# A change to a kernel

A Trainium2 kernel in raw Bass. Each change is traced through the code before it is run; then its result is given, and at the end why.

## The kernel

This version passes the check below. Lines that stand in the diff are not repeated here, as marked.

~~~python
from contextlib import ExitStack
import concourse.bass as bass
from concourse import mybir
F32 = mybir.dt.float32
F32R = mybir.dt.float32r
ALU = mybir.AluOpType
ACT = mybir.ActivationFunctionType
AX_X = mybir.AxisListType.X
P = 128
HEADS = 16
EPS = 1e-8
CLAMP = 256.0
DMA = 16
def build(nc, xT, condT, wT, affT, aff_b, lin_b, block_ones, token_mask, head_diag, dim_eye, outT):
    F, NT = xT.shape
    SD, B = condT.shape
    HD = F // HEADS
    KB = F // P
    SB = SD // P
    HR = P // HD
    T = 256
    N = NT // T
    PER_BATCH = NT // B // T
    TB = T // HR
    TG = P // HEADS
    NG = T // TG
    GJ = NG // HR
    NC = HEADS + HD
    SU = NG // GJ
# ... lines 30 to 35 stand in the diff
    L0, K, O = range(3)
    assert HR == 4 and TG == 8 and GJ * NC <= 512 and NG * HEADS == 512 and W == 2 * GJ
    xT_v = xT.rearrange("(k p) t -> p k t", p=P)
    outT_v = outT.rearrange("(k p) t -> p k t", p=P)
    with ExitStack() as ctx:
        def sb(name, shape, dt=F32):
            return ctx.enter_context(nc.sbuf_tensor(name, [P] + shape, dt))
        def ps(name, shape):
            return ctx.enter_context(nc.psum_tensor(name, [P] + shape, F32))
        def sem(name):
            return ctx.enter_context(nc.semaphore(name))
        w_hi = [sb(f"w_hi{l}", [KB, F], F32R) for l in range(3)]
        w_lo = [sb(f"w_lo{l}", [KB, F], F32R) for l in range(3)]
        style = [sb(f"style{l}", [KB, B]) for l in range(3)]
        style_sq = [sb(f"style_sq{l}", [KB, B]) for l in range(3)]
        demod = [sb(f"demod{l}", [KB, B]) for l in range(3)]
        norm = [sb(f"norm{l}", [KB, B]) for l in range(3)]
        affb_sb = [sb(f"affb{l}", [KB]) for l in range(3)]
        bias_sb = [sb(f"bias{l}", [KB]) for l in range(3)]
        cond_sb = sb("cond", [SB, B])
        ones_f = sb("ones_f", [P])
        ones_r = sb("ones_r", [P], F32R)
        tok_mask = sb("tok_mask", [TG])
# ... lines 59 to 68 stand in the diff
        mx = sb("mx", [NG])
        mx_hi, mx_lo = sb("mx_hi", [NG], F32R), sb("mx_lo", [NG], F32R)
        md_hi, md_lo = sb("md_hi", [NG, HEADS], F32R), sb("md_lo", [NG, HEADS], F32R)
        ex = sb("ex", [NG, HEADS])
        ex_hi, ex_lo = sb("ex_hi", [NG, HEADS], F32R), sb("ex_lo", [NG, HEADS], F32R)
        rcp = sb("rcp", [NG, HEADS])
        err = sb("err", [NG, HEADS])
        prob = sb("prob", [NG, HEADS])
# ... lines 77 to 103 stand in the diff
        a_xhi, v_xlo = sem("a_xhi"), sem("v_xlo")
        v_clip, v_x1 = sem("v_clip"), sem("v_x1")
        a_x1hi, v_x1lo = sem("a_x1hi"), sem("v_x1lo")
        a_krhs = sem("a_krhs")
        pe_s, a_sv = sem("pe_s"), sem("a_sv")
        v_max, v_mhi, v_mlo, v_diag = sem("v_max"), sem("v_mhi"), sem("v_mlo"), sem("v_diag")
        pe_c, v_sub, a_exp = sem("pe_c"), sem("v_sub"), sem("a_exp")
        v_ehi, v_elo, pe_d = sem("v_ehi"), sem("v_elo"), sem("pe_d")
        a_ln, a_rcp, v_err, v_rcp = sem("a_ln"), sem("a_rcp"), sem("v_err"), sem("v_rcp")
        v_prob, v_pbd = sem("v_prob"), sem("v_pbd")
        pe_pv, a_y, v_yr = sem("pe_pv"), sem("a_y"), sem("v_yr")
        a_yhi, v_ylo = sem("a_yhi"), sem("v_ylo")
        v_out = sem("v_out")
        def pe_steps(i):
            def blocks(l, c):
                return [("lin", l, c, m) for m in range(KB)] if 0 <= c < N else []
# ... lines 120 to 129 stand in the diff
                    block_no[step[1:]] = len(block_no)
        def done(l, c, m):
            return block_no[(l, c, m)] + 1
        block = ctx.enter_context(nc.Block())
        @block.sync
        def _(sp):
            def load_x(c):
# ... lines 137 to 154 stand in the diff
                c = i - 1
                if 0 <= c < N:
                    if c == 0:
                        sp.wait_ge(g_zero, 1)
# ... lines 159 to 168 stand in the diff
            for b in range(2):
# ... lines 170 to 215 stand in the diff
                pe.wait_ge(ld_kbd, DMA * HR * (c + 1))
                if c == 0:
                    pe.wait_ge(v_eye, 1)
                for j in range(SU):
                    if SU * c + j >= 2:
                        pe.wait_ge(a_sv, SU * c + j - 1)
                    for q in range(GJ):
                        for u in range(2):
                            g = j * W + 2 * q + u
                            mm = pe.matmul(s_ps[64 * u:64 * u + 64, j % 2, q * NC:(q + 1) * NC],
                                           k_bd[:, :, g], k_rhs[:, :, g], start=True, stop=True)
                    mm.then_inc(pe_s, 1)
            def over_token(c, ready, hi, lo, raised):
                pe.wait_ge(ready, c + 1)
                for r in (hi, lo):
                    mm = pe.matmul(cd_ps[:, :], ones_r[:, :], r[:, :, :].rearrange("p g h -> p (g h)"),
                                   start=(r is hi), stop=(r is lo))
                mm.then_inc(raised, 1)
            def pv(c):
                pe.wait_ge(v_pbd, c + 1)
                if c == 0:
                    pe.wait_ge(v_norm, 3)
                for q in range(GJ):
                    if q % PB == 0 and c:
                        pe.wait_ge(a_y, NPB * (c - 1) + q // PB + 1)
                    for j in range(HR):
                        grp = j * GJ + q
                        mm = pe.matmul(y_ps[HD * j:HD * (j + 1), q // PB, (q % PB) * P:(q % PB + 1) * P],
                                       sv_sb[:, c % 2, grp, HEADS:NC],
# ... lines 245 to 257 stand in the diff
                    elif step[0] == "scores":
                        scores(step[1])
                    elif step[0] == "max":
                        if step[1] == 0:
                            pe.wait_ge(a_ones, 1)
                        else:
                            pe.wait_ge(v_err, step[1])
                        over_token(step[1], v_diag, md_hi, md_lo, pe_c)
                    else:
                        over_token(step[1], v_elo, ex_hi, ex_lo, pe_d)
        @block.scalar
        def _(act):
            def evacuate(l, c, m, out):
                act.wait_ge(pe_lin, done(l, c, m))
                b = c // PER_BATCH
                src = lin_ps[:, block_no[(l, c, m)] % NLB, 0:T]
                if l == O:
# ... lines 275 to 317 stand in the diff
                act.wait_ge(a_ln, c + 1)
                act.activation(rcp[:], rcp[:], ACT.Exp, scale=-1.0).then_inc(a_rcp, 1)
            def x1_hi_of(c, h):
# ... lines 321 to 335 stand in the diff
                               ACT.Copy).then_inc(a_sv, 1)
            def evacuate_y(c, k):
                if c and k == 0:
                    act.wait_ge(v_yr, c)
                act.wait_ge(pe_pv, NPB * c + k + 1)
                act.activation(y_sb[:, :, :, k * 2 * PB:(k + 1) * 2 * PB].rearrange("p h b w -> p w b h"),
                               y_ps[:, k, :].rearrange("p (w b h) -> p w b h", b=HR, h=HEADS),
                               ACT.Copy).then_inc(a_y, 1)
            def exponentials(c):
# ... lines 345 to 416 stand in the diff
            def demod_of(l):
                dve.wait_ge(pe_norm, l + 1)
                dve.tensor_scalar(norm[l][:], y_ps[:, 1, l * KB * B:(l + 1) * KB * B]
# ... lines 420 to 440 stand in the diff
                        v = dve.tensor_copy(yr_sb[HD * hr:HD * (hr + 1), :, j * TB:(j + 1) * TB],
                                            y_v[HD * j:HD * (j + 1), hr::HR, :])
# ... lines 443 to 449 stand in the diff
                dve.tensor_tensor(x1h, x1h, x_sb[:, c % 2, h * half:(h + 1) * half], ALU.add).then_inc(v_x1, 1)
            def maxima(c):
                dve.wait_ge(a_sv, SU * (c + 1))
                dve.tensor_reduce(out=mx[:], in_=sv_sb[:, c % 2, :, 0:HEADS], axis=AX_X,
                                  op=ALU.max).then_inc(v_max, 1)
                dve.wait_ge(v_max, c + 1)
                dve.tensor_copy(mx_hi[:], mx[:]).then_inc(v_mhi, 1)
                dve.wait_ge(v_mhi, c + 1)
                dve.tensor_tensor(mx_lo[:], mx[:], mx_hi[:], ALU.subtract).then_inc(v_mlo, 1)
                dve.wait_ge(v_mlo, c + 1)
                for src, dst in ((mx_hi, md_hi), (mx_lo, md_lo)):
                    v = dve.tensor_tensor(dst[:], src[:].unsqueeze(2).to_broadcast([P, NG, HEADS]),
                                          diag[:].unsqueeze(1).to_broadcast([P, NG, HEADS]), ALU.mult)
                v.then_inc(v_diag, 1)
# ... lines 464 to 470 stand in the diff
                dve.tensor_tensor(err[:], rcp[:], cd_ps[:, :].rearrange("p (g h) -> p g h", h=HEADS),
                                  ALU.mult).then_inc(v_err, 1)
                dve.wait_ge(v_err, c + 1)
                dve.scalar_tensor_tensor(out=rcp[:], in0=err[:], scalar=2.0, in1=rcp[:],
                                         op0=ALU.subtract, op1=ALU.mult).then_inc(v_rcp, 1)
                dve.wait_ge(v_rcp, c + 1)
                dve.scalar_tensor_tensor(out=prob[:], in0=rcp[:], scalar=-1.0, in1=ex[:],
                                         op0=ALU.mult, op1=ALU.mult).then_inc(v_prob, 1)
            def spread_probabilities(c):
                dve.wait_ge(v_prob, c + 1)
                dve.wait_ge(pe_pv, NPB * c)
                for t in range(TG):
                    v = dve.tensor_scalar(p_bd[:, :, t, :], prob[:], tok_mask[:, t:t + 1], None, ALU.mult)
                v.then_inc(v_pbd, 1)
            def subtract_maxima(c):
                dve.wait_ge(pe_c, c + 1)
                dve.tensor_tensor(ex[:], sv_sb[:, c % 2, :, 0:HEADS],
                                  cd_ps[:, :].rearrange("p (g h) -> p g h", h=HEADS),
                                  ALU.subtract).then_inc(v_sub, 1)
            def split_exponentials(c):
                dve.wait_ge(a_exp, c + 1)
# ... lines 492 to 537 stand in the diff
def kernel(**inputs):
    import numpy as np
    import concourse.bacc as bacc
    from concourse.bass_utils import run_bass_kernel_spmd
    x = np.asarray(inputs["x"])
    B, L, F = x.shape
    part = np.arange(P)
    cols = lambda v: np.ascontiguousarray(np.asarray(v).reshape(F // P, P).T)
    turned = lambda a: np.ascontiguousarray(np.asarray(a).T)
    arrays = {"xT": turned(x.reshape(B * L, F)), "condT": turned(inputs["cond_512"])}
    for l, (w, aw, ab, b) in enumerate(_LAYERS):
        arrays[f"wT{l}"], arrays[f"affT{l}"] = turned(inputs[w]), turned(inputs[aw])
        arrays[f"aff_b{l}"], arrays[f"lin_b{l}"] = cols(inputs[ab]), cols(inputs[b])
    HD = F // HEADS
    arrays["block_ones"] = (part[:, None] // HEADS == part[None, :] // HEADS).astype(np.float32)
    arrays["token_mask"] = (part[:, None] // HEADS == np.arange(P // HEADS)[None, :]).astype(np.float32)
    arrays["head_diag"] = (part[:, None] % HEADS == np.arange(HEADS)[None, :]).astype(np.float32)
    arrays["dim_eye"] = (part[:, None] % HD == np.arange(HD)[None, :]).astype(np.float32)
    nc = bacc.Bacc("TRN2", target_bir_lowering=False, num_devices=1)
    d = {n: nc.dram_tensor(n, a.shape, mybir.dt.from_np(a.dtype), kind="ExternalInput").ap() for n, a in arrays.items()}
    outT = nc.dram_tensor("outT", (F, B * L), F32, kind="ExternalOutput").ap()
    three = lambda n: [d[f"{n}{l}"] for l in range(3)]
    build(nc, d["xT"], d["condT"], three("wT"), three("affT"), three("aff_b"), three("lin_b"),
          d["block_ones"], d["token_mask"], d["head_diag"], d["dim_eye"], outT)
    r = run_bass_kernel_spmd(nc, [arrays], core_ids=[0])
    return np.ascontiguousarray(r.results[0]["outT"].T).reshape(B, L, F)
~~~

## The check

Each version is built for the chip and then run in the instruction-level simulator with its race detector on. The run must end, and the outputs must be finite and agree with the reference within bounds. A version can fail by a data race, a semaphore race, a deadlock, NaN or inf, wrong values, a read of memory that it has not written, or a refusal by the build. The simulator fills memory that was never written with NaN and refuses most reads of bytes that still belong to an earlier tile.

## Change 1, to the kernel above

~~~diff
--- before.py
+++ after.py
@@ -30,6 +30,8 @@
     PB = 512 // P
     NPB = GJ // PB
     W = TB // HR
+    DEPTH = 4
+    NX1 = DEPTH + 1
     NLB = 3
     GAIN = (float(SD) ** -0.5, 1.0, 1.0)
     SCALE = float(HD) ** -0.5
@@ -59,10 +61,10 @@
         diag = sb("diag", [HEADS])
         eye = sb("eye", [HD])
         x_sb = sb("x", [2, KB, T])
-        x1_sb = sb("x1", [4, KB, T])
+        x1_sb = sb("x1", [NX1, KB, T])
         x_hi, x_lo = sb("x_hi", [KB, T], F32R), sb("x_lo", [KB, T], F32R)
         x1_hi, x1_lo = sb("x1_hi", [KB, T], F32R), sb("x1_lo", [KB, T], F32R)
-        kx_sb = sb("kx", [KB, T])
+        kx_sb = sb("kx", [2, KB, T])
         k_rhs = sb("k_rhs", [NC, TB])
         k_bd = sb("k_bd", [HR * HEADS, TB])
         sv_sb = sb("sv", [2, NG, NC])
@@ -77,27 +79,28 @@
         p_bd = sb("p_bd", [NG, TG, HEADS])
         y_sb = sb("y", [HEADS, HR, W])
         yr_sb = sb("yr", [KB, T])
-        y_hi, y_lo = sb("y_hi", [KB, T], F32R), sb("y_lo", [KB, T], F32R)
+        y_hi, y_lo = sb("y_hi", [2, KB, T], F32R), sb("y_lo", [2, KB, T], F32R)
         o_sb = sb("o", [2, KB, T])
-        aff_v = [k_rhs[:, :, :].rearrange("p a b -> p (a b)")[:, l * SB * F:(l + 1) * SB * F]
-                 .rearrange("p (s f) -> p s f", s=SB) for l in range(3)]
-        pbd_flat = p_bd[:, :, :, :].rearrange("p a b c -> p (a b c)")
-        w_raw = [pbd_flat[:, 0:KB * F], pbd_flat[:, KB * F:2 * KB * F], sb("w_raw2", [KB * F])[:, :]]
-        w_raw = [w.rearrange("p (k f) -> p k f", k=KB) for w in w_raw]
-        w_sq = sb("w_sq", [KB, F])
+        def halves(t, a, b, n=2):
+            names = [f"d{d}" for d in range(len(t.shape) - 1)]
+            flat = t.rearrange(f"p {' '.join(names)} -> p ({' '.join(names)})")
+            return [flat[:, h * a * b:(h + 1) * a * b].rearrange("p (a b) -> p a b", a=a) for h in range(n)]
+        aff_v = [halves(t, SB, F, 1)[0] for t in (o_sb[:, 0], y_sb[:, :, :, :], yr_sb[:, :, :])]
+        w_raw = halves(p_bd[:, :, :, :], KB, F) + halves(sv_sb[:, :, :, :], KB, F, 1)
+        w_sq = halves(k_bd[:, :, :], KB, F, 1) + halves(x1_sb[:, 1:NX1], KB, F)
         lin_ps = ps("lin_ps", [NLB, 512])
         s_ps = ps("s_ps", [2, 512])
         cd_ps = ps("cd_ps", [512])
         y_ps = ps("y_ps", [NPB, 512])
         ld_const = [sem(f"ld_const{l}") for l in range(3)]
-        ld_small = sem("ld_small")
+        ld_first, ld_small = sem("ld_first"), sem("ld_small")
         ld_x = [sem(f"ld_x{i}") for i in range(2)]
         ld_kbd = sem("ld_kbd")
         st_o = [sem(f"st_o{i}") for i in range(2)]
         g_zero = sem("g_zero")
         v_eye = sem("v_eye")
         pe_style, v_style = sem("pe_style"), sem("v_style")
-        v_ssq, v_wsq = sem("v_ssq"), sem("v_wsq")
+        v_ssq, v_wsq, g_wsq = sem("v_ssq"), sem("v_wsq"), sem("g_wsq")
         pe_norm, v_norm, a_norm, v_demod = sem("pe_norm"), sem("v_norm"), sem("a_norm"), sem("v_demod")
         a_whi, v_wlo, a_ones = sem("a_whi"), sem("v_wlo"), sem("a_ones")
         pe_lin, a_lin = sem("pe_lin"), sem("a_lin")
@@ -120,10 +123,12 @@
             def one(step, c):
                 return [(step, c)] if 0 <= c < N else []
             l0, k, h = blocks(L0, i), blocks(K, i), KB // 2
-            return (l0 + [("setup", K)] * (i == 0) + one("sum", i - 2) + blocks(O, i - 3) + one("scores", i - 1)
-                    + k[:h] + one("pv", i - 2) + k[h:] + one("max", i - 1) + [("setup", O)] * (i == 0))
+            o = blocks(O, i - 4)
+            return (l0[:h] + one("max", i - 2) + l0[h:] + [("setup", K)] * (i == 0) + [("setup", O)] * (i == 1)
+                    + o[:1] + one("sum", i - 2) + o[1:] + k
+                    + one("scores", i - 1) + one("pv", i - 2))
         block_no = {}
-        ITER = N + 3
+        ITER = N + DEPTH
         for i in range(ITER):
             for step in pe_steps(i):
                 if step[0] == "lin":
@@ -137,18 +142,19 @@
                 if c >= 2:
                     sp.wait_ge(v_x1, 2 * (c - 1))
                 sp.dma_start(x_sb[:, c % 2], xT_v[:, :, c * T:(c + 1) * T]).then_inc(ld_x[c % 2], DMA)
-            sp.dma_start(cond_sb[:], condT.rearrange("(s p) b -> p s b", p=P)).then_inc(ld_small, DMA)
-            sp.dma_start(aff_v[0], affT[0].rearrange("(s p) f -> p s f", p=P)).then_inc(ld_small, DMA)
+            def load_affine(l, landed):
+                sp.dma_start(aff_v[l], affT[l].rearrange("(s p) f -> p s f", p=P)).then_inc(landed, DMA)
+                sp.dma_start(affb_sb[l][:], aff_b[l]).then_inc(landed, DMA)
+            sp.dma_start(cond_sb[:], condT.rearrange("(s p) b -> p s b", p=P)).then_inc(ld_first, DMA)
+            load_affine(L0, ld_first)
+            load_x(0)
+            for l in (K, O):
+                sp.dma_start(w_raw[l], wT[l].rearrange("(k p) f -> p k f", p=P)).then_inc(ld_const[l], DMA)
+                load_affine(l, ld_small)
+            for l in range(3):
+                sp.dma_start(bias_sb[l][:], lin_b[l]).then_inc(ld_small, DMA)
             for src, dst in [(block_ones, ones_f), (token_mask, tok_mask), (head_diag, diag), (dim_eye, eye)]:
                 sp.dma_start(dst[:], src).then_inc(ld_small, DMA)
-            for l in range(3):
-                sp.dma_start(affb_sb[l][:], aff_b[l]).then_inc(ld_small, DMA)
-                sp.dma_start(bias_sb[l][:], lin_b[l]).then_inc(ld_small, DMA)
-            for l in (1, 2):
-                sp.dma_start(aff_v[l], affT[l].rearrange("(s p) f -> p s f", p=P)).then_inc(ld_small, DMA)
-            load_x(0)
-            for l in (1, 2):
-                sp.dma_start(w_raw[l], wT[l].rearrange("(k p) f -> p k f", p=P)).then_inc(ld_const[l], DMA)
             for i in range(ITER):
                 if i + 1 < N:
                     load_x(i + 1)
@@ -159,10 +165,10 @@
                     else:
                         sp.wait_ge(pe_s, SU * c)
                     for tb in range(HR):
-                        sp.wait_ge(a_krhs, HR * c + tb + 1)
+                        sp.wait_ge(a_krhs, 2 * (HR * c + tb + 1))
                         sp.dma_start(k_bd[HD * tb:HD * (tb + 1), tb * HEADS:(tb + 1) * HEADS, :],
                                      k_rhs[HD * tb:HD * (tb + 1), 0:HEADS, :]).then_inc(ld_kbd, DMA)
-                c = i - 3
+                c = i - 4
                 if 0 <= c < N:
                     sp.wait_ge(v_out, 2 * (c + 1))
                     sp.dma_start(outT_v[:, :, c * T:(c + 1) * T], o_sb[:, c % 2]).then_inc(st_o[c % 2], DMA)
@@ -170,46 +176,54 @@
                 sp.wait_ge(st_o[b], DMA * len(range(b, N, 2)))
         @block.gpsimd
         def _(pool):
+            for l in (K, O):
+                pool.wait_ge(ld_const[l], DMA)
+                pool.tensor_tensor(w_sq[l], w_raw[l], w_raw[l], ALU.mult).then_inc(g_wsq, 1)
+            pool.wait_ge(pe_norm, 1)
             pool.memset(k_bd[:, :, :], 0.0).then_inc(g_zero, 1)
         @block.tensor
         def _(pe):
-            operands = {L0: (x_hi, x_lo), K: (x1_hi, x1_lo), O: (y_hi, y_lo)}
+            operands = {L0: (x_hi, x_lo), K: (x1_hi, x1_lo)}
             split = {L0: (a_xhi, v_xlo), K: (a_x1hi, v_x1lo), O: (a_yhi, v_ylo)}
             def linear(l, c, m):
                 n = block_no[(l, c, m)]
                 if m == 0:
-                    pe.wait_ge(split[l][0], (c + 1) * (2 if l == K else 1))
-                    pe.wait_ge(split[l][1], (c + 1) * (2 if l == K else 1))
+                    pe.wait_ge(split[l][0], 2 * (c + 1))
+                    pe.wait_ge(split[l][1], 2 * (c + 1))
                     if c == 0:
                         pe.wait_ge(a_whi, l + 1)
                         pe.wait_ge(v_wlo, l + 1)
                 if n >= NLB:
                     pe.wait_ge(a_lin, n - NLB + 1)
-                hi, lo = operands[l]
+                hi, lo = (y_hi[:, c % 2], y_lo[:, c % 2]) if l == O else operands[l]
                 passes = [(k, w, r) for k in range(KB)
                           for w, r in ((w_hi[l], hi), (w_hi[l], lo), (w_lo[l], hi))]
                 for q, (k, w, r) in enumerate(passes):
                     mm = pe.matmul(lin_ps[:, n % NLB, 0:T], w[:, k, m * P:(m + 1) * P], r[:, k, :],
                                    start=(q == 0), stop=(q == len(passes) - 1))
                 mm.then_inc(pe_lin, 1)
-            def styles():
-                pe.wait_ge(ld_small, DMA * SMALL)
-                for l in range(3):
-                    for m in range(KB):
-                        for s in range(SB):
-                            mm = pe.matmul(y_ps[:, 0, (l * KB + m) * B:(l * KB + m + 1) * B],
-                                           aff_v[l][:, s, m * P:(m + 1) * P], cond_sb[:, s, :],
-                                           start=(s == 0), stop=(s == SB - 1))
-                    mm.then_inc(pe_style, 1)
+            def styles(l):
+                pe.wait_ge(ld_first, DMA * FIRST)
+                if l:
+                    pe.wait_ge(ld_small, DMA * SMALL)
+                    pe.wait_ge(v_style, l)
+                for m in range(KB):
+                    for s in range(SB):
+                        mm = pe.matmul(y_ps[:, 0, (l * KB + m) * B:(l * KB + m + 1) * B],
+                                       aff_v[l][:, s, m * P:(m + 1) * P], cond_sb[:, s, :],
+                                       start=(s == 0), stop=(s == SB - 1))
+                mm.then_inc(pe_style, 1)
             def norms(l):
                 pe.wait_ge(v_ssq, l + 1)
-                pe.wait_ge(v_wsq, l + 1)
-                if l:
+                if l == L0:
+                    pe.wait_ge(v_wsq, 1)
+                else:
+                    pe.wait_ge(g_wsq, l)
                     pe.wait_ge(v_norm, l)
                 for m in range(KB):
                     for k in range(KB):
                         mm = pe.matmul(y_ps[:, 1, (l * KB + m) * B:(l * KB + m + 1) * B],
-                                       w_sq[:, k, m * P:(m + 1) * P], style_sq[l][:, k, :],
+                                       w_sq[l][:, k, m * P:(m + 1) * P], style_sq[l][:, k, :],
                                        start=(k == 0), stop=(k == KB - 1))
                 mm.then_inc(pe_norm, 1)
             def scores(c):
@@ -245,13 +259,14 @@
                                        p_bd[:, grp].rearrange("p t h -> p (t h)"), start=True, stop=True)
                     if q % PB == PB - 1:
                         mm.then_inc(pe_pv, 1)
-            styles()
+            styles(L0)
             norms(L0)
             for i in range(ITER):
                 for step in pe_steps(i):
                     if step[0] == "lin":
                         linear(*step[1:])
                     elif step[0] == "setup":
+                        styles(step[1])
                         norms(step[1])
                     elif step[0] == "pv":
                         pv(step[1])
@@ -275,43 +290,49 @@
                     src = src.rearrange("p (j b w) -> p j b w", j=HR, b=HR)
                 act.activation(out, src, ACT.Identity, bias=bias_sb[l][:, m:m + 1],
                                scale=demod[l][:, m, b:b + 1]).then_inc(a_lin, 1)
-            def hi_part(l, c, out, src, k0, k1, raised):
+            def hi_part(l, c, h, out, src, raised):
                 b = c // PER_BATCH
-                for k in range(k0, k1):
+                for k in range(h * KB // 2, (h + 1) * KB // 2):
                     a = act.activation(out[:, k], src[:, k], ACT.Copy, scale=style[l][:, k, b:b + 1])
                 a.then_inc(raised, 1)
-            def x_hi_of(c):
+            def x_hi_of(c, h):
                 act.wait_ge(ld_x[c % 2], DMA * (c // 2 + 1))
                 if c:
                     act.wait_ge(pe_lin, done(L0, c - 1, KB - 1))
-                hi_part(L0, c, x_hi, x_sb[:, c % 2], 0, KB, a_xhi)
+                hi_part(L0, c, h, x_hi, x_sb[:, c % 2], a_xhi)
             def layer_setup(l):
                 act.wait_ge(ld_const[l], DMA)
                 act.activation(w_hi[l][:], w_raw[l], ACT.Copy).then_inc(a_whi, 1)
             def roots(l):
                 act.wait_ge(v_norm, l + 1)
                 act.activation(norm[l][:], norm[l][:], ACT.Sqrt).then_inc(a_norm, 1)
-            def copy_k(c, tb):
-                if tb == 0:
+            def copy_k(c, part):
+                tb, h = part // 2, part % 2
+                if part == 0:
                     act.wait_ge(a_lin, done(K, c, KB - 1))
-                    if c == 0:
-                        act.wait_ge(pe_style, 3)
-                    else:
+                    if c:
                         act.wait_ge(pe_s, SU * c)
-                for hr in range(HR):
+                for hr in range(h * HR // 2, (h + 1) * HR // 2):
                     a = act.activation(k_rhs[HD * tb:HD * (tb + 1), hr:HEADS:HR, :],
-                                       kx_sb[HD * hr:HD * (hr + 1), :, tb * TB:(tb + 1) * TB], ACT.Copy)
+                                       kx_sb[HD * hr:HD * (hr + 1), c % 2, :, tb * TB:(tb + 1) * TB], ACT.Copy)
                 a.then_inc(a_krhs, 1)
             act.dma_start(w_raw[0], wT[0].rearrange("(k p) f -> p k f", p=P)).then_inc(ld_const[0], DMA)
             layer_setup(L0)
             act.wait_ge(v_style, 1)
-            x_hi_of(0)
+            x_hi_of(0, 0)
+            x_hi_of(0, 1)
+            roots(L0)
             layer_setup(K)
-            layer_setup(O)
             act.wait_ge(ld_small, DMA * SMALL)
             act.activation(ones_r[:], ones_f[:], ACT.Copy).then_inc(a_ones, 1)
-            roots(L0)
             act.wait_ge(v_demod, 1)
+            def roots_of_k(_):
+                roots(K)
+                act.wait_ge(v_demod, 2)
+            def roots_of_o(_):
+                layer_setup(O)
+                roots(O)
+                act.wait_ge(v_demod, 3)
             def guess_reciprocal(c):
                 act.wait_ge(pe_d, c + 1)
                 act.activation(rcp[:], cd_ps[:, :].rearrange("p (g h) -> p g h", h=HEADS), ACT.Ln).then_inc(a_ln, 1)
@@ -321,15 +342,18 @@
                 if c and h == 0:
                     act.wait_ge(pe_lin, done(K, c - 1, KB - 1))
                 act.wait_ge(v_x1, 2 * c + h + 1)
-                hi_part(K, c, x1_hi, x1_sb[:, c % 4], h * KB // 2, (h + 1) * KB // 2, a_x1hi)
-            def y_hi_of(c):
+                hi_part(K, c, h, x1_hi, x1_sb[:, c % NX1], a_x1hi)
+            def y_hi_of(c, h):
                 act.wait_ge(v_yr, c + 1)
-                if c:
-                    act.wait_ge(pe_lin, done(O, c - 1, KB - 1))
-                hi_part(O, c, y_hi, yr_sb, 0, KB, a_yhi)
+                if c >= 2:
+                    act.wait_ge(pe_lin, done(O, c - 2, KB - 1))
+                hi_part(O, c, h, y_hi[:, c % 2], yr_sb, a_yhi)
             def evacuate_scores(c, j):
                 if c >= 2 and j == 0:
                     act.wait_ge(pe_pv, NPB * (c - 1))
+                if c == 0 and j == 0:
+                    act.wait_ge(v_wlo, 3)
+                    act.wait_ge(g_wsq, 2)
                 act.wait_ge(pe_s, SU * c + j + 1)
                 act.activation(sv_sb[:, c % 2, j * GJ:(j + 1) * GJ, :],
                                s_ps[:, j % 2, 0:GJ * NC].rearrange("p (g n) -> p g n", n=NC),
@@ -345,72 +369,67 @@
                 act.wait_ge(v_sub, c + 1)
                 act.activation(ex[:], ex[:], ACT.Exp, scale=SCALE).then_inc(a_exp, 1)
             for i in range(ITER):
-                c0, c1, c2, c3 = (i - s if 0 <= i - s < N else None for s in range(4))
-                if c1 is not None:
-                    copy_k(c1, 1)
-                if c0 is not None and c0 >= 4:
-                    act.wait_ge(v_out, 2 * (c0 - 3))
-                for m in range(KB):
-                    if c0 is not None:
-                        evacuate(L0, c0, m, x1_sb[:, c0 % 4, m])
-                    if c3 is not None and m == 0:
-                        y_hi_of(c3)
-                    if c1 is not None and m in (1, 2):
-                        copy_k(c1, m + 1)
-                if c2 is not None:
-                    guess_reciprocal(c2)
+                c0, c1, c2, c3, c4 = range(i, i - 5, -1)
+                if 5 <= i < N:
+                    act.wait_ge(v_out, 2 * (i - 4))
+                if i in (1, 3):
+                    act.wait_ge(pe_norm, 2 if i == 1 else 3)
+                def l0_out(c, m):
+                    evacuate(L0, c, m, x1_sb[:, c % NX1, m])
+                def k_out(c, m):
+                    if m == 0 and c >= 2:
+                        act.wait_ge(a_krhs, 2 * HR * (c - 1))
+                    evacuate(K, c, m, kx_sb[:, c % 2, m])
+                def o_out(c, m):
+                    if m == 0 and c >= 2:
+                        act.wait_ge(st_o[c % 2], DMA * (c // 2))
+                    evacuate(O, c, m, o_sb[:, c % 2, m].rearrange("p (b j w) -> p j b w", b=HR, j=HR))
+                order = [
+                    (c0, l0_out, 0), (c1, copy_k, 2), (c0, l0_out, 1), (c1, copy_k, 3), (c0, l0_out, 2),
+                    (c2, exponentials), (c0, l0_out, 3), (c0, x1_hi_of, 0),
+                    (c4, o_out, 0), (c0, x1_hi_of, 1), (c2, guess_reciprocal), (c4, o_out, 1),
+                    (c1, copy_k, 4), (c4, o_out, 2), (c1, copy_k, 5), (c4, o_out, 3), (c1, copy_k, 6),
+                    (0 - i, roots_of_k), (1 - i if i else -1, roots_of_o),
+                    (c0, k_out, 0), (c1, copy_k, 7), (c0, k_out, 1), (c0, k_out, 2), (c0, k_out, 3),
+                    (i + 1, x_hi_of, 0), (c1, evacuate_scores, 0), (i + 1, x_hi_of, 1),
+                    (c1, evacuate_scores, 1), (c3, y_hi_of, 0), (c1, evacuate_scores, 2), (c3, y_hi_of, 1),
+                    (c1, evacuate_scores, 3), (c2, evacuate_y, 0), (c0, copy_k, 0), (c2, evacuate_y, 1),
+                    (c0, copy_k, 1)]
                 if i == 0:
-                    roots(K)
-                    act.wait_ge(v_demod, 2)
-                if c3 is not None and c3 >= 2:
-                    act.wait_ge(st_o[c3 % 2], DMA * (c3 // 2))
-                for m in range(KB):
-                    if c3 is not None:
-                        evacuate(O, c3, m, o_sb[:, c3 % 2, m].rearrange("p (b j w) -> p j b w", b=HR, j=HR))
-                    if c0 is not None and m < 2:
-                        x1_hi_of(c0, m)
-                for j in range(SU):
-                    if c1 is not None:
-                        evacuate_scores(c1, j)
-                    if i + 1 < N and j == 1:
-                        x_hi_of(i + 1)
-                for m in range(KB):
-                    if c0 is not None:
-                        evacuate(K, c0, m, kx_sb[:, m])
-                    if c2 is not None and m == KB // 2 - 1:
-                        for k in range(NPB):
-                            evacuate_y(c2, k)
-                if i == 0:
-                    roots(O)
-                    act.wait_ge(v_demod, 3)
-                if c0 is not None:
-                    copy_k(c0, 0)
-                if c1 is not None:
-                    exponentials(c1)
+                    at = order.index((c0, k_out, 0))
+                    order[at:at] = [(1, x_hi_of, 0), (1, x_hi_of, 1)]
+                    order = [o for n, o in enumerate(order) if n < at + 2 or o[1] is not x_hi_of]
+                if i >= N:
+                    order = [(c1, copy_k, p) for p in range(2, 2 * HR)] + [
+                        (c2, exponentials), (c4, o_out, 0), (c2, guess_reciprocal), (c4, o_out, 1), (c4, o_out, 2),
+                        (c4, o_out, 3), (c3, y_hi_of, 0), (c3, y_hi_of, 1)] + [
+                        (c1, evacuate_scores, j) for j in range(SU)] + [(c2, evacuate_y, 0), (c2, evacuate_y, 1)]
+                for c, step, *args in order:
+                    if 0 <= c < N:
+                        step(c, *args)
         @block.vector
         def _(dve):
-            def lo_part(l, c, out, src, hi, k0, k1, raised):
+            def lo_part(l, c, h, out, src, hi, made, raised):
                 b = c // PER_BATCH
-                for k in range(k0, k1):
+                dve.wait_ge(made, 2 * c + h + 1)
+                for k in range(h * KB // 2, (h + 1) * KB // 2):
                     v = dve.scalar_tensor_tensor(out=out[:, k], in0=src[:, k], scalar=style[l][:, k, b:b + 1],
                                                  in1=hi[:, k], op0=ALU.mult, op1=ALU.subtract)
                 v.then_inc(raised, 1)
-            def x_lo_of(c):
-                dve.wait_ge(a_xhi, c + 1)
-                lo_part(L0, c, x_lo, x_sb[:, c % 2], x_hi, 0, KB, v_xlo)
+            def x_lo_of(c, h):
+                lo_part(L0, c, h, x_lo, x_sb[:, c % 2], x_hi, a_xhi, v_xlo)
+            def x1_lo_of(c, h):
+                lo_part(K, c, h, x1_lo, x1_sb[:, c % NX1], x1_hi, a_x1hi, v_x1lo)
+            def y_lo_of(c, h):
+                lo_part(O, c, h, y_lo[:, c % 2], yr_sb, y_hi[:, c % 2], a_yhi, v_ylo)
             def style_of(l):
-                dve.wait_ge(pe_style, 3)
+                dve.wait_ge(pe_style, l + 1)
                 dve.scalar_tensor_tensor(
                     out=style[l][:], in0=y_ps[:, 0, l * KB * B:(l + 1) * KB * B].rearrange("p (k b) -> p k b", b=B),
                     scalar=GAIN[l], in1=affb_sb[l][:].unsqueeze(2).to_broadcast([P, KB, B]),
                     op0=ALU.mult, op1=ALU.add).then_inc(v_style, 1)
                 dve.wait_ge(v_style, l + 1)
                 dve.tensor_tensor(style_sq[l][:], style[l][:], style[l][:], ALU.mult).then_inc(v_ssq, 1)
-            def squares(l):
-                dve.wait_ge(ld_const[l], DMA)
-                if l:
-                    dve.wait_ge(pe_norm, l)
-                dve.tensor_tensor(w_sq[:], w_raw[l], w_raw[l], ALU.mult).then_inc(v_wsq, 1)
             def weights_lo(l):
                 dve.wait_ge(a_whi, l + 1)
                 dve.tensor_tensor(w_lo[l][:], w_raw[l], w_hi[l][:], ALU.subtract).then_inc(v_wlo, 1)
@@ -420,21 +439,24 @@
                                   .rearrange("p (k b) -> p k b", b=B), EPS, None, ALU.add).then_inc(v_norm, 1)
                 dve.wait_ge(a_norm, l + 1)
                 dve.reciprocal(demod[l][:], norm[l][:]).then_inc(v_demod, 1)
+            dve.wait_ge(ld_const[L0], DMA)
+            dve.tensor_tensor(w_sq[L0], w_raw[L0], w_raw[L0], ALU.mult).then_inc(v_wsq, 1)
+            dve.wait_ge(ld_first, DMA * FIRST)
+            style_of(L0)
+            weights_lo(L0)
+            x_lo_of(0, 0)
+            x_lo_of(0, 1)
+            demod_of(L0)
+            weights_lo(K)
             dve.wait_ge(ld_small, DMA * SMALL)
-            for l in range(3):
-                style_of(l)
-            squares(L0)
-            weights_lo(L0)
-            x_lo_of(0)
-            demod_of(L0)
-            squares(K)
-            weights_lo(K)
-            dve.wait_ge(v_style, 3)
             dve.tensor_copy(k_rhs[:, HEADS:NC, :], eye[:].unsqueeze(2).to_broadcast([P, HD, TB])).then_inc(v_eye, 1)
-            def copy_y(c, tiles):
+            style_of(K)
+            def copy_y(c, h):
+                tiles = range(h * HR // 2, (h + 1) * HR // 2)
                 dve.wait_ge(a_y, NPB * (c + 1))
                 if c:
-                    dve.wait_ge(a_yhi, c)
+                    dve.wait_ge(a_yhi, 2 * c)
+                    dve.wait_ge(v_ylo, 2 * c)
                 y_v = y_sb[:, :, :, :].rearrange("p h b w -> p h (b w)")
                 for j in tiles:
                     for hr in range(HR):
@@ -443,7 +465,7 @@
                 if HR - 1 in tiles:
                     v.then_inc(v_yr, 1)
             def make_x1(c, h):
-                x1h = x1_sb[:, c % 4, h * half:(h + 1) * half]
+                x1h = x1_sb[:, c % NX1, h * half:(h + 1) * half]
                 dve.wait_ge(a_lin, done(L0, c, (h + 1) * half - 1))
                 dve.tensor_scalar(x1h, x1h, CLAMP, -CLAMP, ALU.min, ALU.max).then_inc(v_clip, 1)
                 dve.wait_ge(v_clip, 2 * c + h + 1)
@@ -464,7 +486,7 @@
             def finish(c, h):
                 oh = o_sb[:, c % 2, h * half:(h + 1) * half]
                 dve.wait_ge(a_lin, done(O, c, (h + 1) * half - 1))
-                dve.tensor_tensor(oh, oh, x1_sb[:, c % 4, h * half:(h + 1) * half], ALU.add).then_inc(v_out, 1)
+                dve.tensor_tensor(oh, oh, x1_sb[:, c % NX1, h * half:(h + 1) * half], ALU.add).then_inc(v_out, 1)
             half = KB // 2
             def refine_reciprocal(c):
                 dve.wait_ge(a_rcp, c + 1)
@@ -492,46 +514,29 @@
                 dve.tensor_copy(ex_hi[:], ex[:]).then_inc(v_ehi, 1)
                 dve.wait_ge(v_ehi, c + 1)
                 dve.tensor_tensor(ex_lo[:], ex[:], ex_hi[:], ALU.subtract).then_inc(v_elo, 1)
+            def demod_of_k(_):
+                demod_of(K)
+            def demod_of_o(_):
+                style_of(O)
+                weights_lo(O)
+                demod_of(O)
             for i in range(ITER):
-                c0, c1, c2, c3 = (i - s if 0 <= i - s < N else None for s in range(4))
-                if c2 is not None:
-                    split_exponentials(c2)
-                if c0 is not None:
-                    make_x1(c0, 0)
-                if c3 is not None:
-                    dve.wait_ge(a_yhi, c3 + 1)
-                    lo_part(O, c3, y_lo, yr_sb, y_hi, 0, KB, v_ylo)
-                if c0 is not None:
-                    make_x1(c0, 1)
-                    if i == 0:
-                        demod_of(K)
-                        squares(O)
-                        weights_lo(O)
-                if c2 is not None:
-                    refine_reciprocal(c2)
-                if c3 is not None:
-                    finish(c3, 0)
-                if c0 is not None:
-                    for h in range(2):
-                        dve.wait_ge(a_x1hi, 2 * c0 + h + 1)
-                        lo_part(K, c0, x1_lo, x1_sb[:, c0 % 4], x1_hi, h * half, (h + 1) * half, v_x1lo)
-                if c3 is not None:
-                    finish(c3, 1)
-                if c2 is not None:
-                    spread_probabilities(c2)
-                if i + 1 < N:
-                    x_lo_of(i + 1)
-                if c1 is not None:
-                    maxima(c1)
-                if i == 0:
-                    demod_of(O)
-                if c2 is not None:
-                    copy_y(c2, range(HR // 2))
-                if c1 is not None:
-                    subtract_maxima(c1)
-                if c2 is not None:
-                    copy_y(c2, range(HR // 2, HR))
-SMALL = 14
+                c0, c1, c2, c3, c4 = range(i, i - 5, -1)
+                order = [
+                    (c2, subtract_maxima), (c0, make_x1, 0), (c2, split_exponentials), (c0, make_x1, 1),
+                    (c3, copy_y, 0), (c0, x1_lo_of, 0), (c0, x1_lo_of, 1),
+                    (0 - i, demod_of_k), (1 - i if i else -1, demod_of_o),
+                    (c2, refine_reciprocal), (c4, finish, 0), (c2, spread_probabilities), (c4, finish, 1),
+                    (c3, copy_y, 1), (i + 1, x_lo_of, 0), (i + 1, x_lo_of, 1),
+                    (c3, y_lo_of, 0), (c3, y_lo_of, 1), (c1, maxima)]
+                if i >= N:
+                    order = [(c2, subtract_maxima), (c2, split_exponentials), (c3, copy_y, 0),
+                             (c2, refine_reciprocal), (c2, spread_probabilities), (c3, copy_y, 1),
+                             (c4, finish, 0), (c4, finish, 1), (c3, y_lo_of, 0), (c3, y_lo_of, 1), (c1, maxima)]
+                for c, step, *args in order:
+                    if 0 <= c < N:
+                        step(c, *args)
+FIRST, SMALL = 3, 11
 _LAYERS = (("L0_cond_weight", "L0_cond_affine_w", "L0_cond_affine_b", "L0_cond_bias"),
            ("L1_cond_k_w", "L1_cond_k_aff_w", "L1_cond_k_aff_b", "L1_cond_k_b"),
            ("L1_cond_o_w", "L1_cond_o_aff_w", "L1_cond_o_aff_b", "L1_cond_o_b"))
~~~

### Trace

1. The hunks, in order.
- `DEPTH = 4`, `NX1 = 5`; `x1_sb` gets 5 slots, `kx_sb`, `y_hi`, `y_lo` get 2.
- Setup aliases: `aff_v` on `o_sb[:, 0]`, `y_sb`, `yr_sb`; `w_raw[O]` on `sv_sb`; `w_sq` on `k_bd` and `x1_sb[:, 1:5]`.
- New semaphores `ld_first`, `g_wsq`.
- `pe_steps` reordered, O at `i - 4`, `ITER = N + 4`.
- SP: loads split over two semaphores, `a_krhs` doubled, store at `i - 4`.
- GpSimd squares K and O, waits `pe_norm`, zeroes `k_bd`.
- PE: split waits doubled, `styles(l)` per layer.
- ACT and DVE: halved steps, order lists, late setups.
- `FIRST, SMALL = 3, 11`.

2. Shapes. `HR == 4` gives HD=32, F=512, KB=4, TB=64, NG=32, GJ=8, NC=48, SU=4, PB=4, NPB=2, W=16. The old `k_rhs` alias held 3·SB·512 in 48·64=3072 elements, so SB ≤ 2. `o_sb[:, 0]`, `yr_sb` (4·256) and `y_sb` (16·4·16) each hold 1024 ≥ SB·F. `sv_sb` holds 3072 ≥ 2048. `k_bd` holds 4096. `w_sq[K]` is `x1` slots 1-2, `w_sq[O]` slots 3-4. SBUF: `x1`, `kx` add 4 KiB each, `y_hi`/`y_lo` 8 KiB; `w_raw2` and `w_sq` free 16 KiB. The net growth is zero.

3. Load counts. `ld_first`: cond, aff, affb = 3. `ld_small`: 2+2+3+4 = 11. Both are awaited at full count. Is `bias_sb[L0]` landed before `l0_out(0,0)`? ACT passes `wait_ge(ld_small, DMA * SMALL)` in its preamble; closed there.

4. Deadlock in trips 0 and 1? PE trip 0: L0 ×4, `styles(K)`, `norms(K)`, K ×4. DVE preamble `style_of(K)` waits `pe_style` 2, which follows L0 block 3; that waits `a_lin` 1, from ACT after `v_demod` 1, which DVE raises earlier. `roots_of_k` waits `v_norm` 2 from `demod_of_k`, after `x1_lo_of`, fed by `x1_hi_of` earlier on ACT. Trip 1: ACT's `wait_ge(pe_norm, 2)` is met in trip 0. PE `norms(O)` waits `v_ssq` 3 from `style_of(O)`, after `x1_lo_of(1, ·)`. ACT reaches `layer_setup(O)` after `copy_k(0, 6)`, raising `a_whi` 3; `weights_lo(O)` and `demod_of(O)` follow, then `roots(O)`. No cycle appears.

5. Deadlock in a middle trip, i=5. PE: L0(5) m0-1, max(3), m2-3, O(1) m0, sum(3), O m1-3, K(5), scores(4), pv(3). max(3) needs `v_diag` 4 (end of trip 4) and `v_err` 3 (trip 4). L0 m2 waits the evacuation three blocks back, K(4) m3, done in trip 4. ACT `l0_out 2` precedes `exponentials`, whose `v_sub` needs only max(3). sum(3) needs `v_elo`, raised before `make_x1(5,1)`. K m0 waits O m1's evacuation and `v_x1lo` 12; DVE's `copy_y(2,0)` before it needs `a_y` 6, `a_yhi` 4, `v_ylo` 4, all from trip 4. scores(4) needs `copy_k(4,7)`, placed after `k_out 0`. `y_hi_of(2,0)` waits `v_yr` 3 from `copy_y(2,1)`, which needs nothing later on ACT. `evacuate_y(3,0)` waits `v_yr` 3 and pv(3). In the tail, i=N+3 runs only O(N-1), `o_out`, `finish` and the store; `y_lo_of(N-1)` ran at N+2. The chains all resolve.

6. PSUM in setup. `styles(K)` writes `y_ps` bank 0 after `v_style` 1; `styles(O)` after 2. `norms(l)` writes bank 1 after `v_norm` l. `pv(0)` waits `v_norm` 3, which follows `style_of(O)` through DVE's self-wait on `v_style`. On `cd_ps`, max(c) waits `v_err` c and sum(c) waits `v_elo`, downstream of `v_sub`.

7. Aliased buffers, first overwrite.
- `k_bd`: memset waits `pe_norm` 1, after PE's read of `w_sq[L0]`; the DMA waits `g_zero`.
- `x1` slot 1 (c=1) and slot 2: `pe_norm` 2 at i=1. Slots 3, 4: `pe_norm` 3 at i=3.
- `sv_sb`: `evacuate_scores(0,0)` waits `v_wlo` 3 and `g_wsq` 2; ACT's own `layer_setup(O)` read is upstream of `v_wlo` 3.
- `p_bd`: `spread_probabilities(0)` waits `v_prob` 1, downstream of `a_sv`, hence of `g_wsq` 2 and `v_wlo` 3.
- `o_sb[:, 0]`, `y_sb`, `yr_sb`: first written after `pe_lin` or `pe_pv` waits on matmuls issued after `styles`. The Trainium skill, "PSUM — Partial Sum Buffer", states that matmuls start and complete in program order.

8. `k_rhs` overwrite. `copy_k(c,0)` waits `pe_s` SU·c: scores(c-1), which waited `ld_kbd` for all four DMAs. In trip c it follows `evacuate_scores(c-1,3)`. Parts 2·tb and 2·tb+1 fill block tb, and SP waits `2*(4c+tb+1)`. Increments are 8 per chunk, matching `2 * HR * (c - 1)` in `k_out`, which covers the reads of chunk c-2 in the same `kx` slot.

9. `x1` rotation. At i=5 slot 0 held chunk 0; the wait is `v_out` 2·(5-4)=2, both `finish(0, ·)` from trip 4. `x1_lo_of(0)` and `x1_hi_of(0)` reads lie upstream through K(0).

10. Hi/lo buffers. `x_hi_of(c,h)` waits L0(c-1) done, which waited `v_xlo` 2c; `x_lo_of` inherits it via `a_xhi`. At i=0 the filter keeps the two inserted `x_hi_of` and drops the later pair, so `a_xhi` reaches 4. `x1_hi_of(c,0)` waits K(c-1). `y_hi_of(c)` waits O(c-2), the last user of that slot. `copy_y(c)` overwrites `yr_sb` after `a_yhi` and `v_ylo` reach 2c. `style[K]` for `x1_hi_of(0,0)`: `v_x1` 1 follows DVE's self-wait on `v_style` 2. `style[O]` is covered by `v_demod` 3.

11. Moved softmax steps. `subtract_maxima(c)` writes `ex`; the last read, `prob` of c-1, is self-awaited in `spread_probabilities(c-1)`. `maxima(c)` rewrites `md_hi` after `subtract_maxima(c-1)` waited `pe_c` c, earlier in the same trip. `ex_hi` rewrite: max(c) follows sum(c-1) on PE. `rcp` rewrite waits `pe_d` c+1, downstream of `v_elo`, after `refine_reciprocal(c-1)` was self-awaited. `prob` rewrite by `refine_reciprocal(c)` against the spread reads of c-1: it waits `a_rcp`; ACT earlier passed `evacuate_y(c-1)`'s `pe_pv` wait, downstream of `v_pbd` c. `sv_sb` slot reuse at `evacuate_scores(c,0)` waits pv(c-2), downstream of that chunk's maxima and subtraction. `y_sb` rewrite waits `v_yr` c.

12. `x_sb` reuse. `load_x(c)` waits `v_x1` 2(c-1), from `make_x1(c-2,1)`, downstream of L0(c-2), which waited both `a_xhi` and `v_xlo`. SP order: `load_x(i+1)` needs trip i-1's `make_x1`; the store of i-4 waits `finish` in trip i, and PE's scores(i-1) has its DMAs issued before that.

13. Legality. GpSimd `tensor_tensor` has fp32 SBUF operands starting at partition 0, no PSUM. Its memset touches `k_bd`, which its squares do not. The matmuls take fp32 views for both operands in `styles` and `norms`. The `copy_k` source keeps three dims after `c % 2`.

14. No fault is traced to a failure. The riskiest new access is `evacuate_scores(0,0)` overwriting `w_raw[O]` in `sv_sb`, closed by `act.wait_ge(v_wlo, 3)` and `act.wait_ge(g_wsq, 2)`. Next comes the squares living in `x1` slots, closed by `act.wait_ge(pe_norm, 2 if i == 1 else 3)`. The forecast is a pass, with a missed race as the residual risk.

Verdict before the run: it passes the check (chance of passing: 77 in 100).

### Result

The version passed the check.

## Why change 1 passed

A near version failed with a data race:

~~~text
RaceCondition: Single-core race (core 0)
WRITE(yr) without proper synchronization with prior op READ(yr) which is DVE instruction #1686, but this WRITE is only synchronized with DVE instructions through #1683.
Prior Instruction I-14728 : DVE TensorScalarPtr wait:S[a_yhi]>=61 out=[dt.float32r@y_lo_set:[[2048, 128], [1, 256]]] in=[dt.float32@yr_set:[[1024, 128], [1, 256]], dt.float32@style2_set+7:[[32, 128], [1, 1]], dt.float32r@y_hi_set:[[2048, 128], [1, 256]]] op0=AluOpType.mult reverse0=False op1=AluOpType.subtract reverse1=False apply_transpose=False is_tensor_scalar_addr=False is_scalar_tensor_tensor=True is_tensor_tensor_scan=False negate_second_output=False 
[cut]
~~~

From that version to this one (the hunks that bear on the fault; 11 others are left out):

~~~diff
--- before.py
+++ after.py
@@ -455,4 +457,5 @@
                 if c:
                     dve.wait_ge(a_yhi, 2 * c)
+                    dve.wait_ge(v_ylo, 2 * c)
                 y_v = y_sb[:, :, :, :].rearrange("p h b w -> p h (b w)")
                 for j in tiles:
~~~

The tightest spot is the single buffer `yr_sb`: `y_lo_of` reads it and the next chunk's `copy_y` overwrites it, both on DVE. `dve.wait_ge(v_ylo, 2 * c)` in `copy_y` orders them, and the near version lacks that line.

The message's read, I-14728, waits `a_yhi>=61`, so 2c+h+1=61: chunk 30, half 0. `style2_set+7` with rows of 32 gives B=8, batch 7, four chunks a batch, N=32. The message does not show the write; it is likely `copy_y(31, 0)` in trip 34. Through trip 32, `maxima` follows `y_lo_of`, and its `dve.wait_ge(v_max, c + 1)` covers the reads. In trip 33 `maxima` has no chunk, and trip 34 opens on `copy_y`. Its `a_yhi` wait of 62 reaches back only to `v_yr` from `copy_y(30, 1)`, likely #1683, two `finish` instructions before #1686. The added wait asks `v_ylo` 62, both halves of chunk 30.

In the kernel before the change, `refine_reciprocal` and its self-wait on `v_err` stood between the O `lo_part` and `copy_y` in the same trip.

The rule, as the message applies it to DVE: a write needs a wait or an explicit drain between it and an earlier read, even on the same engine. The Trainium skill, "VectorE: DVE Perf Modes", measures stale same-engine read-after-write; on write-after-read it does not say, and the chip case is not run.

The trace in hindsight. Step 10 carried the point that the near version's run tests: "`copy_y(c)` overwrites `yr_sb` after `a_yhi` and `v_ylo` reach 2c". It did not run trips 33 and 34, the one place where that wait has no `maxima` self-wait behind it, and step 14 ranked the `sv_sb` and `x1` aliases above it. Step 2 inferred SB ≤ 2 from the old alias, since SD is not printed; the pass settles that the affine views fit. The pass also settles step 14's doubt about a missed race, for the simulator's detector only.

To carry over. When a pipeline is deepened and its steps are reordered, run the last trips by hand for each single-slot buffer that one engine reads and then overwrites: steps whose self-waits cover the pair in middle trips drop out there. Look for a wait on the reader's own semaphore, as `copy_y` has on `v_ylo`.
